# A change to a kernel

A Trainium2 kernel in raw Bass. Each change is traced through the code before it is run; then its result is given, and at the end why.

## The inputs

From the reference program:

~~~python
kernel_name = 'mk_adj_preln_d2_adj_r2_2b9f6e'
~~~

The reference program's inputs, by name, type and shape:

~~~text
x: float32 [3327, 256]
adj: float32 [3327, 3327]
L0_gnn_W_sa: float32 [256, 256]
L0_gnn_a_sa: float32 [1, 512]
L0_gnn_W_gcnb: float32 [256, 256]
L0_gnn_b_gcnb: float32 [256]
L0_gnn_Wa: float32 [1, 512]
L0_gnn_ba: float32 [1]
L0_gnn_Wb: float32 [1, 512]
L0_gnn_bb: float32 [1]
L1_gnn_W: float32 [256, 256]
L1_gnn_b: float32 [256]
~~~

## The kernel

This version passes the check below. Parts that the changes do not touch are left out, as marked.

~~~python
from contextlib import ExitStack
import concourse.bass as bass
from concourse import mybir
F32 = mybir.dt.float32
F16 = mybir.dt.float16
BF16 = mybir.dt.bfloat16
U32 = mybir.dt.uint32
ALU = mybir.AluOpType
ACT = mybir.ActivationFunctionType
P = 128
QUAD = 32
LN_EPS = 1e-5
SUM_EPS = 1e-5
SLOPE = 0.01
def gnn_kernel(nc, x, adj, W_sa, a_sa, W_g, b_g, Wa, ba, Wb, bb, W1, b1, out):
    N, D = x.shape
    PAIRS = -(-N // (2 * P))
    TILES = 2 * PAIRS
    QN = TILES * QUAD
    HALVES = D // P
    LAST = PAIRS - 1
    RING = 8
    LAG = 6
    ONE, G0, T0, HIW = D, D + 2, 2 * D + 2, 2 * D + 4
    LOW = 2 * D + 2
    GROUPS = [(0, 2), (2, 4), (4, 8), (8, PAIRS)]
    BATCHES = [(0, 1), (1, 2), (2, 4), (4, 6), (6, 8), (8, PAIRS)]
    CHUNKS = [(0, 6), (6, PAIRS)]
    NC = len(CHUNKS)
    ORDER = [LAST - 1, LAST] + list(range(LAST - 1))
    def chunk_of(u):
        return [c for c, (a, b) in enumerate(CHUNKS) if a <= u < b][0]
    def batch_of(i):
        return [n for n, (a, b) in enumerate(BATCHES) if a <= i < b][0]
    def group_of(i):
        return [g for g, (a, b) in enumerate(GROUPS) if a <= i < b][0]
    with ExitStack() as ctx:
        def sb(name, shape, dt=F32):
            return ctx.enter_context(nc.sbuf_tensor(name, shape, dt))
        def ps(name, banks=1):
# ... lines 41 to 51 stand in the diff
        Z = sb("Z", [P, RING, 2, 2 * P])
        E2 = sb("E2", [P, RING, 2, 2 * P], BF16)
        srw = sb("srw", [P, TILES, 6])
        sr99 = sb("sr99", [P, TILES])
        sr01 = sb("sr01", [P, TILES])
        el = sb("el", [P, TILES])
# ... lines 58 to 67 left out
        hTh = sb("hTh", [P, 2, HALVES, 2 * P], F16)
        hTl = sb("hTl", [P, 2, HALVES, 2 * P], F16)
        ident = sb("ident", [P, P])
# ... lines 71 to 77 stand in the diff
        wabs = sb("wabs", [P, 4])
        wmax0 = sb("wmax0", [P, 4])
        wmax = sb("wmax", [P, 4])
        winv = sb("winv", [P, 4])
        wh = sb("wh", [P, HALVES, 2 * D], F16)
# ... lines 83 to 91 stand in the diff
        rsg = sb("rsg", [P, 2])
        zg = sb("zg", [P, 2, 2])
# ... lines 94 to 97 left out
        ub = sb("ub", [P, 2, D])
        wm = sb("wm", [P, 2, D])
        wx = sb("wx", [P, 2, D])
        late = sb("late", [P, 8, D])
        wsg = [late[:, 0:2], late[:, 2:4]]
        w1 = late[:, 4:6]
        arep = late[:, 6:8].rearrange("p k d -> p (k d)")
        hp = late[:, 0:2]
        hpw = late[:, 2:4]
        osb = [late[:, 4:6], late[:, 6:8]]
# ... lines 108 to 113 stand in the diff
        pw = ps("pw")
        dn = accA[1]
        def bank(t, e):
            return t[:, 512 * e:512 * e + 512]
        x_in = [sem(f"x_in{g}") for g in range(len(GROUPS))]
        wsg_in = sem("wsg_in")
# ... lines 120 to 123 left out
        w1_in = sem("w1_in")
        bias_in = sem("bias_in")
        rep_in = sem("rep_in")
# ... lines 127 to 145 left out
        hTh_ok = sem("hTh_ok")
        hTl_ok = sem("hTl_ok")
# ... lines 148 to 156 stand in the diff
        lo_ok = sem("lo_ok")
        th_ok = sem("th_ok")
# ... lines 159 to 166 left out
        adj_in = [sem(f"adj_in{c}") for c in range(NC)]
        tr_ok = sem("tr_ok")
# ... lines 169 to 180 left out
        ub_ok = sem("ub_ok")
# ... lines 182 to 190 left out
        hT1_ps = sem("hT1_ps")
        hT1h_ok = sem("hT1h_ok")
# ... lines 193 to 211 stand in the diff
        def load_x(engine, g, quadrants=range(4)):
            u0, u1 = GROUPS[g]
            for b in quadrants:
                full = u1 if (b < 3 or u1 < PAIRS) else PAIRS - 1
                src = bass.AP(x.tensor, (QN * b + 64 * u0) * D, [[2 * D, QUAD], [64 * D, full - u0], [1, 2 * D]])
                dst = xs[32 * b:32 * b + 32, 2 * u0:2 * full, :].rearrange("p (u v) d -> p u (v d)", v=2)
                engine.dma_start(dst, src).then_inc(x_in[g], 16)
                if full < u1:
                    r0 = QN * b + 64 * full
                    src = bass.AP(x.tensor, r0 * D, [[2 * D, QUAD - 1], [1, 2 * D]])
                    dst = xs[96:96 + QUAD - 1, 2 * full:2 * u1, :].rearrange("p v d -> p (v d)")
                    engine.dma_start(dst, src).then_inc(x_in[g], 16)
                    src = bass.AP(x.tensor, (N - 1) * D, [[D, 1], [1, D]])
                    engine.dma_start(xs[P - 1:P, 2 * full, :], src).then_inc(x_in[g], 16)
        def x_count(g):
            return 16 * (4 if g < len(GROUPS) - 1 else 6)
# ... lines 228 to 240 stand in the diff
            sp.wait_ge(pads, 2)
# ... lines 242 to 261 stand in the diff
            pool.memset(ones[:], 1.0).then_inc(consts, 1)
            pool.memset(halfs[:], -0.5).then_inc(consts, 1)
            pool.memset(epss[:], LN_EPS).then_inc(consts, 1)
            pool.memset(HI[:, :, ONE:G0], 1.0).then_inc(consts, 1)
            pool.wait_ge(id0, 1)
            pool.affine_select(out=ident[:], in_=ident[:], compare_op=ALU.not_equal, fill=1.0, base=0,
                               pattern=[[-1, P]], channel_multiplier=1).then_inc(consts, 1)
            def load_adj(m, c):
                u0, u1 = CHUNKS[c]
                if m >= 1:
                    pool.wait_ge(tr_ok, NC * (m - 1) + c + 1)
                if m == LAST:
                    pool.memset(stage[:, 1, 3, 64 * u0:64 * u1], 0.0).then_inc(padrow, 1)
                    pool.wait_ge(padrow, c + 1)
                for b in range(4):
                    w0, w1_ = 64 * u0, min(64 * u1, QN if b < 3 else QN - 1)
                    base = m * 64 * N + QN * b + w0
                    if m < LAST:
                        src = bass.AP(adj.tensor, base, [[2 * N, QUAD], [N, 2], [QN * N, 4], [1, w1_ - w0]])
                        pool.dma_start(stage[32 * b:32 * b + 32, :, :, w0:w1_], src).then_inc(adj_in[c], 16)
                        continue
                    for e, r0, r1, rows in ((0, 0, 4, QUAD), (1, 0, 3, QUAD), (1, 3, 4, QUAD - 1)):
                        src = bass.AP(adj.tensor, base + (e + r0 * QN) * N,
                                      [[2 * N, rows], [QN * N, r1 - r0], [1, w1_ - w0]])
                        pool.dma_start(stage[32 * b:32 * b + rows, e, r0:r1, w0:w1_], src).then_inc(adj_in[c], 16)
            def inv_stds(n):
                a, b = BATCHES[n]
                pool.wait_ge(stats, b)
                pool.tensor_tensor(ve[:, a:b], mv[:, a:b, :, 1], epss[:, 0:b - a], ALU.add).then_inc(vplus, 1)
                pool.wait_ge(vplus, n + 1)
                pool.tensor_tensor(rstd[:, a:b], ve[:, a:b], halfs[:, 0:b - a], ALU.pow).then_inc(rstd_ok, 1)
# ... lines 293 to 303 stand in the diff
                pool.wait_ge(srw_ok, i + 1)
                pool.wait_ge(winv_ok, 1)
                tiles = slice(2 * i, 2 * i + 2)
                if i >= 1:
                    pool.wait_ge(tc_ok, i)
                pool.tensor_scalar(tcol[:], srw[:, tiles, 4:6], winv[:, 2:3], None, ALU.mult).then_inc(tcol_ok, 1)
                pool.wait_ge(tcol_ok, i + 1)
                pool.tensor_copy(HI[:, tiles, T0:HIW], tcol[:]).then_inc(th_ok, 1)
                pool.wait_ge(th_ok, i + 1)
                pool.tensor_tensor(LO[:, tiles, 2 * D:LOW], tcol[:], HI[:, tiles, T0:HIW],
                                   ALU.subtract).then_inc(tc_ok, 1)
# ... lines 315 to 329 left out
            def with_bias(m):
# ... lines 331 to 335 left out
                for e in range(2):
                    ins = pool.tensor_scalar(wm[:, e], bgrep[:], gate[:, e, 1:2], None, ALU.mult)
                ins.then_inc(bgb_ok, 1)
                pool.wait_ge(bgb_ok, m + 1)
                pool.wait_ge(ub_ok, 2 * m + 2)
                pool.tensor_tensor(wm[:], wm[:], ub[:], ALU.add).then_inc(bg_ok, 1)
            def residual(m):
                pool.wait_ge(wx_ok, m + 1)
                pool.tensor_scalar(wx[:], wx[:], 0.5, 0.5, ALU.mult, ALU.add).then_inc(half_ok, 1)
                pool.wait_ge(half_ok, m + 1)
                tiles = slice(2 * m, 2 * m + 2)
                pool.tensor_tensor(xs[:, tiles], xs[:, tiles], wx[:], ALU.add).then_inc(x1_ok, 1)
            def inv_std1(m):
                pool.wait_ge(stats1, m + 1)
# ... lines 350 to 358 stand in the diff
            for m in range(1, PAIRS):
                residual(m - 1)
                if m + 3 <= LAST:
# ... lines 362 to 382 stand in the diff
            for k in range(PAIRS):
# ... lines 384 to 390 stand in the diff
            act.wait_ge(consts, 5)
            act.activation(unused[:], halfs[:, 0, 0:1], ACT.Exp)
            def norm(i):
                act.wait_ge(x_in[group_of(i)], x_count(group_of(i)))
                act.wait_ge(nmr_ok, batch_of(i) + 1)
                if i >= 2:
                    act.wait_ge(hT_ps, i - 1)
                for e in range(2):
                    act.activation(hf[:, i % 2, e], xs[:, 2 * i + e], ACT.Relu, bias=nmr[:, i, e:e + 1],
                                   scale=rstd[:, i, e:e + 1]).then_inc(hf_ok, 1)
            def turned(i):
# ... lines 402 to 404 left out
                act.activation(hTh[:, i % 2].rearrange("p h n -> p (h n)"), tp[:], ACT.Copy).then_inc(hTh_ok, 1)
                act.activation(hT[:, i % 2].rearrange("p h n -> p (h n)"), tp[:], ACT.Copy).then_inc(hT_ok, 1)
            def first_weights(k):
                act.wait_ge(winv_ok, 1 if k < 2 else 2)
                src = wsg[k] if k < 2 else w1
                dst = wh[:, :, k * D:(k + 1) * D] if k < 2 else w1h[:]
                act.activation(dst, src, ACT.Copy, scale=winv[:, (0, 1, 3)[k]:(0, 1, 3)[k] + 1]).then_inc(whi_ok, 1)
            def first_halves(i):
                act.wait_ge(dn_ps, i + 1)
                src = dn[:].rearrange("p (e k d) -> p e k d", e=2, k=2)
# ... lines 415 to 427 stand in the diff
                    act.wait_ge(unit_done, n - RING + 1)
                for v in range(2):
                    t = 2 * u + v
                    ins = act.activation(Z[:, n % RING, v], slw[:, m], ACT.Relu, bias=sr99[:, t:t + 1],
                                         scale=1.0 - SLOPE)
                ins.then_inc(pl_ok, 1)
            def expo(m, u):
                n = m * PAIRS + u
                act.wait_ge(pl_ok, n + 1)
                for v in range(2):
                    t = 2 * u + v
                    ins = act.activation(Z[:, n % RING, v], Z[:, n % RING, v], ACT.Exp, bias=sr01[:, t:t + 1],
                                         scale=-1.0)
                ins.then_inc(exp_ok, 1)
            def gate_exp(m):
                act.wait_ge(zg_ok, m + 1)
                act.activation(eg[:], zg[:], ACT.Exp, scale=-1.0).then_inc(eg_ok, 1)
            def gated_b(m):
# ... lines 446 to 453 stand in the diff
                if m >= 1:
                    act.wait_ge(x1_ok, m)
                act.activation(wx[:], wm[:], ACT.Tanh, scale=0.5).then_inc(wx_ok, 1)
            def norm1(m):
# ... lines 458 to 460 left out
                for e in range(2):
                    act.activation(hf[:, 0, e], xs[:, 2 * m + e], ACT.Relu, bias=nmr[:, m, e:e + 1],
                                   scale=rstd[:, m, e:e + 1]).then_inc(hf1_ok, 1)
            def turned1(m):
                act.wait_ge(hT1_ps, m + 1)
                act.wait_ge(dn1_ps, m) if m else act.wait_ge(dn_ps, PAIRS)
# ... lines 467 to 479 stand in the diff
                if s + 2 < PAIRS:
                    norm(s + 2)
                if 0 <= s - 4 < PAIRS:
                    expo(0, s - 4)
                if s < PAIRS:
# ... lines 485 to 495 stand in the diff
            for m in range(1, PAIRS):
                for u in range(PAIRS + 1):
# ... lines 498 to 518 left out
            norm1(LAST)
            turned1(LAST)
# ... lines 521 to 526 stand in the diff
                    act.dma_start(dst, osb[k % 2].rearrange("p e d -> p (e d)")).then_inc(o_out[k % 2], 16)
                    return
                dst = bass.AP(out.tensor, m * (64 * D), [[QN * D, 3], [2 * D, QUAD], [1, 2 * D]])
                act.dma_start(dst, osb[k % 2][0:96].rearrange("p e d -> p (e d)")).then_inc(o_out[k % 2], 16)
                dst = bass.AP(out.tensor, (3 * QN + 64 * m) * D, [[2 * D, QUAD - 1], [1, 2 * D]])
                act.dma_start(dst, osb[k % 2][96:P - 1].rearrange("p e d -> p (e d)")).then_inc(o_out[k % 2], 16)
                dst = bass.AP(out.tensor, (N - 1) * D, [[D, 1], [1, D]])
                act.dma_start(dst, osb[k % 2][P - 1:P, 0]).then_inc(o_out[k % 2], 16)
            for k in range(PAIRS):
                store_out(k)
            act.wait_ge(o_out[0], out_count(LAST, 0))
            act.wait_ge(o_out[1], out_count(LAST, 1))
        @block.tensor
        def _(pe):
            def transposes(dst, src):
                for h in range(HALVES):
                    for e in range(2):
                        ins = pe.transpose(dst[:, (2 * h + e) * P:(2 * h + e + 1) * P],
                                           src[:, e, h * P:(h + 1) * P], ident[:])
                return ins
            def turn(i):
                pe.wait_ge(hf_ok, 2 * i + 2)
                if i >= 1:
                    pe.wait_ge(hT_ok, i)
                transposes(tp, hf[:, i % 2]).then_inc(hT_ps, 1)
            def keep_busy(n):
                for _ in range(n):
                    pe.matmul(accA[0][:, 0:2 * P], ones[:].bitcast(BF16)[:, 0:P], ones[:].bitcast(BF16), start=True,
                              stop=True)
            def turn_weights():
                pe.wait_ge(wrows_in, 32)
                pe.transpose(pw[:, 0:8], wrows[:], ident[0:8, 0:8]).then_inc(wturn, 1)
            def project(i):
                if i == 0:
                    pe.wait_ge(wprep, 2 * HALVES)
# ... lines 562 to 577 stand in the diff
                pe.wait_ge(hTl_ok, i + 1)
                for e in range(2):
# ... lines 580 to 582 left out
                    for h in range(HALVES):
                        pe.matmul(bank(dn, e), hTh[:, i % 2, h, rows], wh[:, h], start=(h == 0), stop=False)
                        pe.matmul(bank(dn, e), hTh[:, i % 2, h, rows], wl[:, h], start=False, stop=False)
                        ins = pe.matmul(bank(dn, e), hTl[:, i % 2, h, rows], wh[:, h], start=False,
                                        stop=(h == HALVES - 1))
                ins.then_inc(dn_ps, 1)
# ... lines 589 to 592 left out
            def neighbours(m, u):
                if u in [a for a, _ in CHUNKS]:
                    pe.wait_ge(tr_ok, NC * m + chunk_of(u) + 1)
                if u == 0 and m >= 2:
                    pe.wait_ge(ub_ok, 2 * (m - 1))
# ... lines 598 to 602 left out
                for v in range(2):
# ... lines 604 to 612 stand in the diff
                n = m * PAIRS + u
# ... lines 614 to 620 left out
                for v in range(2):
                    t = 2 * u + v
                    for e in range(2):
# ... lines 624 to 626 left out
                        dst = bank(accE, e)
                        pe.matmul(dst[:, 0:D + 1], zhi, HI[:, t, 0:D + 1], start=(t == 0), stop=False)
                        pe.matmul(dst[:, 0:D], zhi, LO[:, t, 0:D], start=False, stop=False)
                        ins = pe.matmul(dst[:, 0:D + 1], zlo, HI[:, t, 0:D + 1], start=False,
                                        stop=(t == TILES - 1))
                ins.then_inc(unit_done, 1)
# ... lines 633 to 635 left out
                transposes(tp, hf[:, 0]).then_inc(hT1_ps, 1)
# ... lines 637 to 644 stand in the diff
                for e in range(2):
                    rows = slice(e * P, (e + 1) * P)
                    dst = pw[:, e * D:(e + 1) * D]
                    for h in range(HALVES):
                        pe.matmul(dst, hTh[:, 0, h, rows], w1h[:, h], start=(h == 0), stop=False)
                        pe.matmul(dst, hTh[:, 0, h, rows], w1l[:, h], start=False, stop=False)
                        ins = pe.matmul(dst, hTl[:, 0, h, rows], w1h[:, h], start=False, stop=(h == HALVES - 1))
                ins.then_inc(dn1_ps, 1)
            SETS = [accA[1], accA[0], accE]
            def pooled(k, u):
                m = ORDER[k]
                if u == 0:
                    if k == 0:
                        pe.wait_ge(ub_ok, 2 * LAST)
                    elif k == 1:
                        pe.wait_ge(ub_ok, 2 * PAIRS)
# ... lines 661 to 696 stand in the diff
                    spread_weights(3, 4, 2)
# ... lines 698 to 701 left out
                if s + 1 < PAIRS:
                    project(s + 1)
# ... lines 704 to 719 left out
            for u in range(PAIRS):
                unit(LAST, u)
                if u >= 4:
                    pooled(0, u - 4)
                if u == 11:
                    dense1(LAST - 2)
            pooled(0, 9)
            turn1(LAST - 1)
            for u in range(4):
                pooled(1, u)
# ... lines 730 to 750 stand in the diff
            dve.memset(xs[96:P, TILES - 1, :], 0.0).then_inc(pads, 1)
            dve.memset(bias6[:, 0:1], 0.0)
            dve.memset(bias6[:, 3:6], 0.0).then_inc(bias_pad, 1)
            def row_stats(i):
                dve.wait_ge(x_in[group_of(i)], x_count(group_of(i)))
                if i >= 2:
                    dve.wait_ge(stats, i - 1)
                for e in range(2):
                    ins = dve.bn_stats(bst[:, i % 2, e], xs[:, 2 * i + e])
                ins.then_inc(bnr, 1)
                dve.wait_ge(bnr, i + 1)
                for e in range(2):
                    ins = dve.bn_aggr(mv[:, i, e], bst[:, i % 2, e])
                ins.then_inc(stats, 1)
            def minus_mean(n):
                a, b = BATCHES[n]
                dve.wait_ge(rstd_ok, n + 1)
                dve.scalar_tensor_tensor(out=nmr[:, a:b], in0=mv[:, a:b, :, 0], scalar=-1.0, in1=rstd[:, a:b],
                                         op0=ALU.mult, op1=ALU.mult).then_inc(nmr_ok, 1)
            def score_weights():
                dve.wait_ge(wsg_in, 32)
                dve.wait_ge(arep_in, 16)
                for h in range(HALVES):
                    for k, dst in enumerate((w6[:, 3, h:h + 1], w6[:, 0, h:h + 1])):
# ... lines 775 to 786 stand in the diff
                ins.then_inc(wdiag_ok, 1)
            def scales(k0, k1, done):
                dve.wait_ge(wspread, done)
                dve.tensor_reduce(out=wmax0[:, k0:k1],
                                  in_=accE[:, 0:(k1 - k0) * P].rearrange("p (k n) -> p k n", k=k1 - k0),
                                  axis=mybir.AxisListType.X, op=ALU.max).then_inc(wmax_c, 1)
                dve.wait_ge(wmax_c, 2 * done - 1)
                dve.tensor_scalar(wmax[:, k0:k1], wmax0[:, k0:k1], 1e-30, None, ALU.max).then_inc(wmax_c, 1)
                dve.wait_ge(wmax_c, 2 * done)
                dve.reciprocal(winv[:, k0:k1], wmax[:, k0:k1]).then_inc(winv_ok, 1)
# ... lines 797 to 805 left out
            def turned_second(i):
                dve.wait_ge(hTh_ok, i + 1)
                dve.wait_ge(hT_ok, i + 1)
                dve.tensor_tensor(hTl[:, i % 2], hT[:, i % 2], hTh[:, i % 2], ALU.subtract).then_inc(hTl_ok, 1)
# ... lines 810 to 824 left out
            def turn_adj(m, c):
                u0, u1 = CHUNKS[c]
# ... lines 827 to 834 left out
                for e in range(2):
                    src = stage[:, e].bitcast(U32).rearrange("p b (u r) -> p b u r", r=QUAD)[:, :, u0:u1]
                    dst = adjT[m % 2][:, u0:u1, e].rearrange("p u (b c) v -> p b u (c v)", b=4).bitcast(U32)
                    ins = dve.transpose(dst, src)
                ins.then_inc(tr_ok, 1)
            def mask(m, u):
                n = m * PAIRS + u
                dve.wait_ge(exp_ok, n + 1)
                dve.wait_ge(tr_ok, NC * m + chunk_of(u) + 1)
                rows = adjT[m % 2][:, u].rearrange("p e i v -> p v (e i)")
                dve.tensor_tensor(Z[:, n % RING], rows, Z[:, n % RING], ALU.mult).then_inc(mask_ok, 1)
            def split(m, u):
# ... lines 847 to 849 left out
                dve.tensor_tensor(E2[:, n % RING], Z[:, n % RING], hi, ALU.subtract).then_inc(e2_ok, 1)
# ... lines 851 to 857 stand in the diff
            def gates(m):
                dve.wait_ge(eg_ok, m + 1)
                dve.tensor_scalar(eg1[:], eg[:], 1.0, None, ALU.add).then_inc(gate_c, 1)
                dve.wait_ge(gate_c, m + 1)
                if m >= 1:
                    dve.wait_ge(ub_ok, 2 * m)
                    dve.wait_ge(bg_ok, m)
                dve.reciprocal(gate[:], eg1[:]).then_inc(gate_ok, 1)
                dve.wait_ge(gate_ok, m + 1)
                dve.tensor_tensor(gscale[:], gate[:], bass.AP(wmax[:].tensor, 0, [[4, P], [0, 2], [1, 2]]),
                                  ALU.mult).then_inc(gscale_ok, 1)
            def row_sums(m):
# ... lines 870 to 872 left out
                for e in range(2):
                    ins = dve.scalar_tensor_tensor(out=ssum[:, e:e + 1], in0=el[:, 2 * m + e:2 * m + e + 1],
# ... lines 875 to 886 left out
            def row_stats1(m):
                dve.wait_ge(x1_ok, m + 1)
                for e in range(2):
                    ins = dve.bn_stats(bst[:, 0, e], xs[:, 2 * m + e])
                ins.then_inc(bnr1, 1)
                dve.wait_ge(bnr1, m + 1)
                for e in range(2):
                    ins = dve.bn_aggr(mv[:, m, e], bst[:, 0, e])
                ins.then_inc(stats1, 1)
            def minus_mean1(m):
                dve.wait_ge(rstd1_ok, m + 1)
                dve.scalar_tensor_tensor(out=nmr[:, m], in0=mv[:, m, :, 0], scalar=-1.0, in1=rstd[:, m],
                                         op0=ALU.mult, op1=ALU.mult).then_inc(nmr1_ok, 1)
            def turned_second1(m):
                dve.wait_ge(hT1h_ok, m + 1)
                dve.tensor_tensor(hTl[:, 0].rearrange("p h n -> p (h n)"), tp[:],
                                  hTh[:, 0].rearrange("p h n -> p (h n)"), ALU.subtract).then_inc(hT1l_ok, 1)
# ... lines 904 to 928 stand in the diff
            for s in range(PAIRS + 4):
                if s < PAIRS:
                    take_scores(s)
                if s in (0, 1, 2, 5):
                    minus_mean({0: 2, 1: 3, 2: 4, 5: 5}[s])
                if s + 1 < PAIRS:
                    turned_second(s + 1)
                if s < PAIRS:
                    second_halves(s)
                for j in (2 * s + 4, 2 * s + 5):
                    if j < PAIRS:
# ... lines 940 to 946 stand in the diff
                    second_weights(2)
# ... lines 948 to 983 left out
            second_halves1(LAST - 1)
# ... lines 985 to 1017 stand in the diff
    import numpy as _np
# ... lines 1019 to 1032 left out
~~~

## The check

Each version is built for the chip and then run in the instruction-level simulator with its race detector on. The run must end, and the outputs must be finite and agree with the reference within bounds. A version can fail by a data race, a semaphore race, a deadlock, NaN or inf, wrong values, a read of memory that it has not written, or a refusal by the build. The simulator fills memory that was never written with NaN and refuses most reads of bytes that still belong to an earlier tile.

## Change 1, to the kernel above

~~~diff
--- before.py
+++ after.py
@@ -41,11 +41,12 @@
             return ctx.enter_context(nc.psum_tensor(name, [P, banks * 512], F32))
         def sem(name):
             return ctx.enter_context(nc.semaphore(name))
+        sl_store = nc.dram_tensor("sl_store", [PAIRS, 2 * P], F32, kind="Internal").ap()
         adjT_store = nc.dram_tensor("adjT_store", [PAIRS, P, PAIRS * 256], U32, kind="Internal").ap()
         xs = sb("xs", [P, TILES, D])
         HI = sb("HI", [P, TILES, HIW], F16)
         LO = sb("LO", [P, TILES, LOW], F16)
-        HI1 = sb("HI1", [P, TILES, D + 2], F16)
+        HI1 = sb("HI1", [P, TILES, D], F16)
         LO1 = sb("LO1", [P, TILES, D], F16)
         stage = sb("stage", [P, 2, 4, QN], BF16)
         adjT = [sb(f"adjT{k}", [P, PAIRS, 2, P, 2], BF16) for k in range(2)]
@@ -71,7 +72,6 @@
         w6 = sb("w6", [P, 6, HALVES])
         bias6 = sb("bias6", [P, 6])
         wrows = sb("wrows", [8, P])
-        diag = sb("diag", [P, 2, P])
         ones = sb("ones", [P, P])
         bgrep = sb("bgrep", [P, D])
         b1rep = sb("b1rep", [P, D])
@@ -83,9 +83,11 @@
         wl = sb("wl", [P, HALVES, 2 * D], F16)
         w1h = sb("w1h", [P, HALVES, D], F16)
         w1l = sb("w1l", [P, HALVES, D], F16)
-        degm = sb("degm", [P, 2])
-        drp = sb("drp", [P, 2])
-        drw = sb("drw", [P, 2])
+        degs = sb("degs", [P, TILES])
+        degm = sb("degm", [P, TILES])
+        drp = sb("drp", [P, TILES])
+        drw = sb("drw", [P, TILES])
+        selfw = sb("selfw", [P, TILES])
         tcol = sb("tcol", [P, 2, 2])
         ssum = sb("ssum", [P, 2])
         rs = sb("rs", [P, 2])
@@ -108,6 +110,8 @@
         prod = [wm[:, 0], wm[:, 1], wx[:, 0], wx[:, 1]]
         wdiag = ub[:].rearrange("p e d -> p (e d)").rearrange("p (k n) -> p k n", k=4)
         slw = LO1[:].rearrange("p (m e) d -> p m (e d)", e=2).bitcast(F32)
+        adj1 = [adjT[1][:], adjT[0][:],
+                stage[:].rearrange("p e b q -> p (e b q)").rearrange("p (u e i v) -> p u e i v", u=PAIRS, e=2, v=2)]
         accE = ps("accE", 2)
         accA = [ps("accA0", 2), ps("accA1", 2)]
         tp = ps("tp")
@@ -148,9 +152,8 @@
         proj = sem("proj")
         srw_ok = sem("srw_ok")
         sr99_ok = sem("sr99_ok")
-        diag_ok = sem("diag_ok")
-        wide = sem("wide")
-        sl_ok = sem("sl_ok")
+        sl_out = sem("sl_out")
+        sl_in = sem("sl_in")
         el_ok = sem("el_ok")
         dn_ps = sem("dn_ps")
         hi_ok = sem("hi_ok")
@@ -193,19 +196,19 @@
         hT1l_ok = sem("hT1l_ok")
         dn1_ps = sem("dn1_ps")
         hi1_ok = sem("hi1_ok")
-        one1_ok = sem("one1_ok")
         lo1_ok = sem("lo1_ok")
-        adj_ld = [[sem(f"adj_ld{c}_{b}") for b in range(2)] for c in range(NC)]
+        adj_ld = [[sem(f"adj_ld{c}_{b}") for b in range(3)] for c in range(NC)]
         part_done = [sem(f"part_done{c}") for c in range(NC)]
         hp_ok = sem("hp_ok")
         hpw_c = sem("hpw_c")
         hpw_ok = sem("hpw_ok")
         bgb_ok = sem("bgb_ok")
         tcol_ok = sem("tcol_ok")
-        deg_c = sem("deg_c")
+        degm_ok = sem("degm_ok")
         drp_ok = sem("drp_ok")
         drw_ok = sem("drw_ok")
-        pt_c = sem("pt_c")
+        selfw_ok = sem("selfw_ok")
+        tile_done = sem("tile_done")
         y_ok = sem("y_ok")
         o_ok = sem("o_ok")
         o_out = [sem("o_out0"), sem("o_out1")]
@@ -228,13 +231,12 @@
         def adj_count(m, c):
             return 16 * (4 * (m + 1) if m < LAST else 4 * LAST + 12)
         def out_count(k, b):
-            return 16 * sum(3 if ORDER[j] == LAST else 1 for j in range(k + 1) if j % 2 == b)
+            return 16 * sum({LAST: 3, LAST - 2: 2}.get(ORDER[j], 1) for j in range(k + 1) if j % 2 == b)
         block = ctx.enter_context(nc.Block())
         @block.sync
         def _(sp):
-            for k, w in enumerate((W_sa, W_g)):
-                sp.dma_start(wsg[k], w.rearrange("(h p) o -> p h o", p=P)).then_inc(wsg_in, 16)
-            load_x(sp, 0, (2, 3))
+            load_x(sp, 0, (0, 1))
+            sp.dma_start(wsg[0], W_sa.rearrange("(h p) o -> p h o", p=P)).then_inc(wsg_in, 16)
             for k, w in enumerate((ba, bb)):
                 sp.dma_start(bias6[:, 1 + k:2 + k], bass.AP(w.tensor, 0, [[0, P], [1, 1]])).then_inc(bias_in, 16)
             sp.wait_ge(wsg_in, 32)
@@ -242,20 +244,37 @@
             load_x(sp, 1)
             load_x(sp, 2)
             load_x(sp, 3)
-            sp.dma_start(w1, W1.rearrange("(h p) o -> p h o", p=P)).then_inc(w1_in, 16)
-            sp.dma_start(bgrep[:], bass.AP(b_g.tensor, 0, [[0, P], [1, D]])).then_inc(rep_in, 16)
-            sp.dma_start(b1rep[:], bass.AP(b1.tensor, 0, [[0, P], [1, D]])).then_inc(rep_in, 16)
-            for m in range(LAST - 1):
+            def spread_left(i):
+                sp.wait_ge(srw_ok, i + 1)
+                sp.dma_start(bass.AP(sl_store.tensor, 2 * P * i, [[1, P], [P, 2]]), srw[:, 2 * i:2 * i + 2, 3],
+                             allow_slow_non_contiguous=True).then_inc(sl_out, 16)
+                sp.wait_ge(sl_out, 16 * (i + 1))
+                if i >= 1:
+                    sp.wait_ge(sl_in, 16 * i)
+                sp.dma_start(slw[:, i], bass.AP(sl_store.tensor, 2 * P * i, [[0, P], [1, 2 * P]])).then_inc(sl_in, 16)
+            def keep_adj(m):
                 sp.wait_ge(tr_ok, NC * (m + 1))
                 sp.dma_start(adjT_store[m], adjT[m % 2][:].rearrange("p u e i v -> p (u e i v)").bitcast(U32)
                              ).then_inc(stored[m % 2], 16)
+            for i in range(PAIRS):
+                spread_left(i)
+                if i == 0:
+                    sp.dma_start(w1, W1.rearrange("(h p) o -> p h o", p=P)).then_inc(w1_in, 16)
+                    sp.dma_start(bgrep[:], bass.AP(b_g.tensor, 0, [[0, P], [1, D]])).then_inc(rep_in, 16)
+                    sp.dma_start(b1rep[:], bass.AP(b1.tensor, 0, [[0, P], [1, D]])).then_inc(rep_in, 16)
+                if i == 6:
+                    keep_adj(0)
+            for m in range(1, LAST - 1):
+                keep_adj(m)
             for b in range(2):
                 sp.wait_ge(stored[b], 16 * len(range(b, LAST - 1, 2)))
+            sp.wait_ge(tr_ok, NC * PAIRS)
             for k in range(2, PAIRS):
                 for c, (u0, u1) in enumerate(CHUNKS):
-                    sp.wait_ge(part_done[c], k - 1)
-                    dst = adjT[(k + 1) % 2][:, u0:u1].rearrange("p u e i v -> p (u e i v)").bitcast(U32)
-                    sp.dma_start(dst, adjT_store[ORDER[k], :, 256 * u0:256 * u1]).then_inc(adj_ld[c][k % 2], 16)
+                    if k >= 3:
+                        sp.wait_ge(part_done[c], k - 2)
+                    dst = adj1[k % 3][:, u0:u1].rearrange("p u e i v -> p (u e i v)").bitcast(U32)
+                    sp.dma_start(dst, adjT_store[ORDER[k], :, 256 * u0:256 * u1]).then_inc(adj_ld[c][k % 3], 16)
         @block.gpsimd
         def _(pool):
             pool.memset(ident[:], 0.0).then_inc(id0, 1)
@@ -293,11 +312,6 @@
             def score_parts(i):
                 pool.wait_ge(srw_ok, i + 1)
                 tiles = slice(2 * i, 2 * i + 2)
-                if i >= 1:
-                    pool.wait_ge(wide, i)
-                for e in range(2):
-                    ins = pool.tensor_scalar(diag[:, e], ident[:], srw[:, 2 * i + e, 3:4], None, ALU.mult)
-                ins.then_inc(diag_ok, 1)
                 pool.tensor_scalar(sr99[:, tiles], srw[:, tiles, 0], 1.0 - SLOPE, None, ALU.mult).then_inc(sr99_ok, 1)
                 pool.tensor_scalar(sr01[:, tiles], srw[:, tiles, 0], -SLOPE, None, ALU.mult).then_inc(sr99_ok, 1)
             def gate_columns(i):
@@ -350,9 +364,6 @@
                 pool.tensor_tensor(ve[:, m], mv[:, m, :, 1], epss[:, 0], ALU.add).then_inc(vplus1, 1)
                 pool.wait_ge(vplus1, m + 1)
                 pool.tensor_tensor(rstd[:, m], ve[:, m], halfs[:, 0], ALU.pow).then_inc(rstd1_ok, 1)
-            def one_column(m):
-                pool.wait_ge(el_ok, 1)
-                pool.memset(HI1[:, 2 * m:2 * m + 2, D:D + 2], 1.0).then_inc(one1_ok, 1)
             load_adj(3, 0)
             with_bias(0)
             load_adj(3, 1)
@@ -362,21 +373,23 @@
                     load_adj(m + 3, 0)
                 inv_std1(m - 1)
                 with_bias(m)
-                one_column(m - 1)
                 if m + 3 <= LAST:
                     load_adj(m + 3, 1)
             residual(LAST)
             inv_std1(LAST)
-            one_column(LAST)
             def self_term(k):
                 tiles = slice(2 * ORDER[k], 2 * ORDER[k] + 2)
                 if k < 2:
                     pool.wait_ge(lo1_ok, LAST + k)
                 if k >= 1:
                     pool.wait_ge(y_ok, 2 * k)
-                pool.tensor_tensor(hp, HI1[:, tiles, 0:D], LO1[:, tiles, :], ALU.add).then_inc(hp_ok, 1)
+                pool.tensor_tensor(hp, HI1[:, tiles, :], LO1[:, tiles, :], ALU.add).then_inc(hp_ok, 1)
                 pool.wait_ge(hp_ok, k + 1)
-                pool.tensor_scalar(hpw, hp, wmax[:, 3:4], None, ALU.mult).then_inc(hpw_c, 1)
+                pool.wait_ge(selfw_ok, 1)
+                for e in range(2):
+                    t = 2 * ORDER[k] + e
+                    ins = pool.tensor_scalar(hpw[:, e], hp[:, e], selfw[:, t:t + 1], None, ALU.mult)
+                ins.then_inc(hpw_c, 1)
                 pool.wait_ge(hpw_c, k + 1)
                 pool.tensor_tensor(hpw, hpw, bass.AP(b1rep[:].tensor, 0, [[D, P], [0, 2], [1, D]]),
                                    ALU.add).then_inc(hpw_ok, 1)
@@ -384,7 +397,8 @@
                 self_term(k)
         @block.scalar
         def _(act):
-            load_x(act, 0, (0, 1))
+            load_x(act, 0, (2, 3))
+            act.dma_start(wsg[1], W_g.rearrange("(h p) o -> p h o", p=P)).then_inc(wsg_in, 16)
             for k, w in enumerate((Wa, Wb)):
                 act.dma_start(wrows[4 * k:4 * k + 4, :], w.rearrange("o (r p) -> (o r) p", p=P)).then_inc(wrows_in, 16)
             act.dma_start(arep, bass.AP(a_sa.tensor, 0, [[0, P], [1, 2 * D]])).then_inc(arep_in, 16)
@@ -415,13 +429,10 @@
                 for e in range(2):
                     dst = bass.AP(HI[:].tensor, (2 * i + e) * HIW, [[TILES * HIW, P], [G0, 2], [1, D]])
                     act.activation(dst, src[:, e], ACT.Copy).then_inc(hi_ok, 1)
-            def left(i):
-                act.wait_ge(wide, i + 1)
-                act.activation(slw[:, i], pw[:, 256:512], ACT.Copy).then_inc(sl_ok, 1)
             def leaky(m, u):
                 n = m * PAIRS + u
-                if n == 0:
-                    act.wait_ge(sl_ok, 1)
+                if u == 0:
+                    act.wait_ge(sl_in, 16 * (m + 1))
                 if m == 0:
                     act.wait_ge(sr99_ok, 2 * u + 2)
                 if n >= RING:
@@ -446,8 +457,10 @@
                 act.wait_ge(gscale_ok, m + 1)
                 if m >= 1:
                     act.wait_ge(bg_ok, m)
-                for e in range(2):
-                    act.activation(ub[:, e], bank(accA[m % 2], e)[:, 0:D], ACT.Copy,
+                act.activation(degs[:, 2 * m:2 * m + 2], accA[m % 2][:].rearrange("p (e n) -> p e n", e=2)[:, :, 0],
+                               ACT.Copy)
+                for e in range(2):
+                    act.activation(ub[:, e], bank(accA[m % 2], e)[:, 2:D + 2], ACT.Copy,
                                    scale=gscale[:, e, 1:2]).then_inc(ub_ok, 1)
             def half_tanh(m):
                 act.wait_ge(wm_ok, 2 * m + 2)
@@ -467,13 +480,13 @@
                 act.activation(hTh[:, 0].rearrange("p h n -> p (h n)"), tp[:], ACT.Copy).then_inc(hT1h_ok, 1)
             def first_halves1(m):
                 act.wait_ge(dn1_ps, m + 1)
-                act.activation(HI1[:, 2 * m:2 * m + 2, 0:D], pw[:].rearrange("p (e d) -> p e d", e=2),
+                act.activation(HI1[:, 2 * m:2 * m + 2, :], pw[:].rearrange("p (e d) -> p e d", e=2),
                                ACT.Copy).then_inc(hi1_ok, 1)
             norm(0)
-            norm(1)
             turned(0)
             first_weights(0)
             first_weights(1)
+            norm(1)
             for s in range(PAIRS + 5):
                 if s + 1 < PAIRS:
                     turned(s + 1)
@@ -485,11 +498,9 @@
                     first_halves(s)
                 if 0 <= s - 3 < PAIRS:
                     leaky(0, s - 3)
-                if s < PAIRS:
-                    left(s)
                 if s == 5:
                     first_weights(2)
-            act.wait_ge(sl_ok, PAIRS)
+            act.wait_ge(srw_ok, PAIRS)
             act.activation(el[:], srw[:, :, 3], ACT.Exp, scale=SLOPE).then_inc(el_ok, 1)
             gate_exp(0)
             gated_b(0)
@@ -521,6 +532,12 @@
             first_halves1(LAST)
             def store_out(k):
                 m = ORDER[k]
+                if k == LAST:
+                    for e in range(2):
+                        act.wait_ge(o_ok, k + 1 + e)
+                        dst = bass.AP(out.tensor, (m * 64 + e) * D, [[QN * D, 4], [2 * D, QUAD], [1, D]])
+                        act.dma_start(dst, osb[k % 2][:, e]).then_inc(o_out[k % 2], 16)
+                    return
                 act.wait_ge(o_ok, k + 1)
                 if m < LAST:
                     dst = bass.AP(out.tensor, m * (64 * D), [[QN * D, 4], [2 * D, QUAD], [1, 2 * D]])
@@ -562,16 +579,12 @@
                     pe.wait_ge(w6_ok, 2)
                 pe.wait_ge(hT_ok, i + 1)
                 if i >= 1:
-                    pe.wait_ge(sl_ok, i)
+                    pe.wait_ge(srw_ok, i)
                 for e in range(2):
                     for h in range(HALVES):
                         ins = pe.matmul(pw[:, 6 * e:6 * e + 6], hT[:, i % 2, h, e * P:(e + 1) * P], w6[:, :, h],
                                         start=(h == 0), stop=(h == HALVES - 1))
                 ins.then_inc(proj, 1)
-            def widen(i):
-                pe.wait_ge(diag_ok, i + 1)
-                pe.matmul(pw[:, 256:512], ones[:], diag[:].rearrange("p e n -> p (e n)"), start=True,
-                          stop=True).then_inc(wide, 1)
             def dense(i):
                 if i == 0:
                     pe.wait_ge(wlo_ok, 2)
@@ -604,9 +617,9 @@
                     t = 2 * u + v
                     for e in range(2):
                         w = adjT[m % 2][:, u, e, :, v]
-                        dst = bank(accA[m % 2], e)[:, 0:D + 2]
-                        pe.matmul(dst, w, HI[:, t, G0:HIW], start=(t == 0), stop=False)
-                        ins = pe.matmul(dst, w, LO[:, t, D:LOW], start=False, stop=(t == TILES - 1))
+                        dst = bank(accA[m % 2], e)
+                        pe.matmul(dst[:, 0:D + 4], w, HI[:, t, ONE:HIW], start=(t == 0), stop=False)
+                        ins = pe.matmul(dst[:, 2:D + 4], w, LO[:, t, D:LOW], start=False, stop=(t == TILES - 1))
                 if u == LAST:
                     ins.then_inc(a_done, 1)
             def unit(m, u):
@@ -637,8 +650,7 @@
             def dense1(m):
                 if m == 0:
                     pe.wait_ge(wlo_ok, 3)
-                    pe.wait_ge(sl_ok, PAIRS)
-                    pe.wait_ge(sr99_ok, 2 * PAIRS)
+                    pe.wait_ge(srw_ok, PAIRS)
                 else:
                     pe.wait_ge(lo1_ok, m)
                 pe.wait_ge(hT1l_ok, m + 1)
@@ -661,36 +673,46 @@
                     elif k == 2:
                         pe.wait_ge(wm_ok, 2 * PAIRS)
                     else:
-                        pe.wait_ge(pt_c, k - 2)
+                        pe.wait_ge(y_ok, 2 * (k - 2))
                 if k >= 2 and u in [a for a, _ in CHUNKS]:
-                    pe.wait_ge(adj_ld[chunk_of(u)][k % 2], 16 * (k // 2))
-                if k < 2:
+                    pe.wait_ge(adj_ld[chunk_of(u)][k % 3], 16 * ((k - 2) // 3 + 1))
+                if k < 3:
                     pe.wait_ge(lo1_ok, u + 1)
-                    pe.wait_ge(one1_ok, u + 1)
                 for v in range(2):
                     t = 2 * u + v
                     for e in range(2):
-                        w = adjT[(k + 1) % 2][:, u, e, :, v]
-                        dst = bank(SETS[k % 3], e)
-                        pe.matmul(dst[:, 0:D + 1], w, HI1[:, t, 0:D + 1], start=(t == 0), stop=False)
-                        ins = pe.matmul(dst[:, 0:D], w, LO1[:, t, :], start=False, stop=(t == TILES - 1))
+                        w = adj1[k % 3][:, u, e, :, v]
+                        dst = bank(SETS[k % 3], e)[:, 0:D]
+                        pe.matmul(dst, w, HI1[:, t, :], start=(t == 0), stop=False)
+                        ins = pe.matmul(dst, w, LO1[:, t, :], start=False, stop=(t == TILES - 1))
                 if u + 1 in [b for _, b in CHUNKS]:
                     ins.then_inc(part_done[chunk_of(u)], 1)
+            def pooled_tile(k, e):
+                if e == 0:
+                    pe.wait_ge(y_ok, 2 * (k - 2))
+                for u in range(PAIRS):
+                    if e == 0 and u in [a for a, _ in CHUNKS]:
+                        pe.wait_ge(adj_ld[chunk_of(u)][k % 3], 16 * ((k - 2) // 3 + 1))
+                    for v in range(2):
+                        t = 2 * u + v
+                        w = adj1[k % 3][:, u, e, :, v]
+                        dst = bank(SETS[k % 3], e)[:, 0:D]
+                        pe.matmul(dst, w, HI1[:, t, :], start=(t == 0), stop=False)
+                        ins = pe.matmul(dst, w, LO1[:, t, :], start=False, stop=(t == TILES - 1))
+                ins.then_inc(tile_done, 1)
             pe.wait_ge(consts, 5)
             keep_busy(16)
             turn_weights()
-            keep_busy(10)
+            keep_busy(8)
             spread_weights(0, 3, 1)
-            keep_busy(10)
+            keep_busy(4)
             turn(0)
-            keep_busy(6)
-            turn(1)
-            project(0)
+            keep_busy(16)
             for s in range(PAIRS):
                 dense(s)
-                if s < 2:
-                    keep_busy(4)
-                widen(s)
+                if s == 0:
+                    turn(1)
+                    project(0)
                 if s + 2 < PAIRS:
                     turn(s + 2)
                 if s == 4:
@@ -730,21 +752,24 @@
             dense1(LAST - 1)
             for u in range(4, 10):
                 pooled(1, u)
-            pooled(0, LAST - 2)
-            pooled(1, LAST - 2)
+            for u in range(2):
+                pooled(2, u)
             turn1(LAST)
-            pooled(0, LAST - 1)
-            pooled(1, LAST - 1)
+            for u in range(2, 5):
+                pooled(2, u)
             dense1(LAST)
-            for u in range(6):
+            for u in range(5, 8):
                 pooled(2, u)
-            pooled(0, LAST)
-            pooled(1, LAST)
-            for u in range(6, PAIRS):
+            for k in range(2):
+                for u in range(10, PAIRS):
+                    pooled(k, u)
+            for u in range(8, PAIRS):
                 pooled(2, u)
-            for k in range(3, PAIRS):
+            for k in range(3, LAST):
                 for u in range(PAIRS):
                     pooled(k, u)
+            for e in range(2):
+                pooled_tile(LAST, e)
         @block.vector
         def _(dve):
             dve.memset(stage[96:P, :, :, QN - 1:QN], 0.0).then_inc(pads, 1)
@@ -775,12 +800,13 @@
                         dve.tensor_tensor_reduce(out=prod[2 * h + k], in0=wsg[0][:, h, :],
                                                  in1=arep[:, k * D:(k + 1) * D], scale=1.0, scalar=0.0, op0=ALU.mult,
                                                  op1=ALU.add, accum_out=dst).then_inc(wprep, 1)
-            def largest(k0, k1, done):
+            def largest(k0, k1):
                 for k in range(k0, k1):
                     src = [wsg[0].rearrange("p h d -> p (h d)"), wsg[1].rearrange("p h d -> p (h d)"),
                            w6[:, 4:6, :].rearrange("p k h -> p (k h)"), w1.rearrange("p h d -> p (h d)")][k]
                     dve.tensor_reduce(out=wabs[:, k:k + 1], in_=src, axis=mybir.AxisListType.X, op=ALU.max,
                                       apply_absolute_value=True).then_inc(wabs_ok, 1)
+            def on_diagonal(k0, k1):
                 dve.wait_ge(wabs_ok, k1)
                 for k in range(k0, k1):
                     ins = dve.tensor_scalar(wdiag[:, k], ident[:], wabs[:, k:k + 1], None, ALU.mult)
@@ -851,7 +877,7 @@
             def gate_args(m):
                 dve.wait_ge(a_done, m + 1)
                 for e in range(2):
-                    ins = dve.scalar_tensor_tensor(out=zg[:, e], in0=bank(accA[m % 2], e)[:, D:D + 2],
+                    ins = dve.scalar_tensor_tensor(out=zg[:, e], in0=bank(accA[m % 2], e)[:, D + 2:D + 4],
                                                    scalar=wmax[:, 2:3], in1=srw[:, 2 * m + e, 1:3], op0=ALU.mult,
                                                    op1=ALU.add)
                 ins.then_inc(zg_ok, 1)
@@ -904,25 +930,27 @@
             def second_halves1(m):
                 dve.wait_ge(hi1_ok, m + 1)
                 dve.tensor_tensor(LO1[:, 2 * m:2 * m + 2, :], pw[:].rearrange("p (e d) -> p e d", e=2),
-                                  HI1[:, 2 * m:2 * m + 2, 0:D], ALU.subtract).then_inc(lo1_ok, 1)
+                                  HI1[:, 2 * m:2 * m + 2, :], ALU.subtract).then_inc(lo1_ok, 1)
             def gate_weights():
                 dve.wait_ge(wturn, 1)
                 rows = pw[:, 0:8].rearrange("p (k r) -> p k r", k=2)
                 dve.tensor_copy(w6[:, 4:6, :], rows[:, :, 0:2]).then_inc(w6_ok, 1)
                 dve.tensor_copy(w6[:, 1:3, :], rows[:, :, 2:4]).then_inc(w6_ok, 1)
                 dve.wait_ge(w6_ok, 2)
+            row_stats(0)
             gate_weights()
             dve.wait_ge(wsg_in, 32)
-            largest(0, 3, 1)
-            row_stats(0)
+            largest(0, 2)
+            minus_mean(0)
+            largest(2, 3)
+            on_diagonal(0, 3)
+            row_stats(1)
             scales(0, 3, 1)
-            minus_mean(0)
-            row_stats(1)
-            score_weights()
-            minus_mean(1)
+            turned_second(0)
             second_weights(0)
             second_weights(1)
-            turned_second(0)
+            minus_mean(1)
+            score_weights()
             row_stats(2)
             row_stats(3)
             turns = {3: (0, 0), 4: (0, 1), 7: (1, 0), 8: (1, 1)}
@@ -940,7 +968,8 @@
                         row_stats(j)
                 if s == 3:
                     dve.wait_ge(w1_in, 16)
-                    largest(3, 4, 2)
+                    largest(3, 4)
+                    on_diagonal(3, 4)
                 if s == 4:
                     scales(3, 4, 2)
                 if s == 6:
@@ -985,33 +1014,48 @@
             minus_mean1(LAST)
             turned_second1(LAST)
             second_halves1(LAST)
+            def degrees():
+                dve.wait_ge(ub_ok, 2 * PAIRS)
+                dve.tensor_scalar(degm[:], degs[:], 1.0, None, ALU.max).then_inc(degm_ok, 1)
+                dve.wait_ge(degm_ok, 1)
+                dve.reciprocal(drp[:], degm[:]).then_inc(drp_ok, 1)
+                dve.wait_ge(drp_ok, 1)
+                dve.tensor_scalar(drw[:], drp[:], wmax[:, 3:4], None, ALU.mult).then_inc(drw_ok, 1)
+                dve.tensor_scalar(selfw[:], drp[:], 1.0, wmax[:, 3:4], ALU.add, ALU.mult).then_inc(selfw_ok, 1)
+                dve.wait_ge(drw_ok, 1)
+            def pooled_out(k, e):
+                t = 2 * ORDER[k] + e
+                dve.scalar_tensor_tensor(out=[wx, wm][k % 2][:, e], in0=bank([accA[1], accA[0], accE][k % 3], e)[:, 0:D],
+                                         scalar=drw[:, t:t + 1], in1=hpw[:, e], op0=ALU.mult,
+                                         op1=ALU.add).then_inc(y_ok, 1)
             def output(k):
                 m = ORDER[k]
-                acc = [accA[1], accA[0], accE][k % 3]
                 dve.wait_ge(part_done[NC - 1], k + 1)
-                dve.wait_ge(hp_ok, k + 1)
-                for e in range(2):
-                    dve.tensor_scalar(degm[:, e:e + 1], bank(acc, e)[:, D:D + 1], 1.0, None,
-                                      ALU.max).then_inc(deg_c, 1)
-                dve.tensor_tensor(wm[:], acc[:].rearrange("p (e n) -> p e n", e=2)[:, :, 0:D], hp,
-                                  ALU.add).then_inc(pt_c, 1)
-                dve.wait_ge(deg_c, 2 * k + 2)
-                dve.reciprocal(drp[:], degm[:]).then_inc(drp_ok, 1)
-                dve.wait_ge(drp_ok, k + 1)
-                dve.tensor_scalar(drw[:], drp[:], wmax[:, 3:4], None, ALU.mult).then_inc(drw_ok, 1)
-                dve.wait_ge(drw_ok, k + 1)
-                dve.wait_ge(pt_c, k + 1)
                 dve.wait_ge(hpw_ok, k + 1)
-                for e in range(2):
-                    dve.scalar_tensor_tensor(out=wx[:, e], in0=wm[:, e], scalar=drw[:, e:e + 1], in1=hpw[:, e],
-                                             op0=ALU.mult, op1=ALU.add).then_inc(y_ok, 1)
+                if k >= 2:
+                    dve.wait_ge(o_ok, k - 1)
+                for e in range(2):
+                    pooled_out(k, e)
                 dve.wait_ge(y_ok, 2 * k + 2)
                 if k >= 2:
                     dve.wait_ge(o_out[k % 2], out_count(k - 2, k % 2))
-                dve.scalar_tensor_tensor(out=osb[k % 2], in0=wx[:], scalar=0.0, in1=xs[:, 2 * m:2 * m + 2],
+                dve.scalar_tensor_tensor(out=osb[k % 2], in0=[wx, wm][k % 2][:], scalar=0.0, in1=xs[:, 2 * m:2 * m + 2],
                                          op0=ALU.max, op1=ALU.add).then_inc(o_ok, 1)
-            for k in range(PAIRS):
+            def output_tile(k, e):
+                dve.wait_ge(tile_done, e + 1)
+                dve.wait_ge(hpw_ok, k + 1)
+                dve.wait_ge(o_ok, k - 1)
+                pooled_out(k, e)
+                dve.wait_ge(y_ok, 2 * k + 1 + e)
+                dve.wait_ge(o_out[k % 2], out_count(k - 2, k % 2))
+                dve.scalar_tensor_tensor(out=osb[k % 2][:, e], in0=[wx, wm][k % 2][:, e], scalar=0.0,
+                                         in1=xs[:, 2 * ORDER[k] + e],
+                                         op0=ALU.max, op1=ALU.add).then_inc(o_ok, 1)
+            degrees()
+            for k in range(LAST):
                 output(k)
+            for e in range(2):
+                output_tile(LAST, e)
 _INS = ['x', 'adj', 'L0_gnn_W_sa', 'L0_gnn_a_sa', 'L0_gnn_W_gcnb', 'L0_gnn_b_gcnb', 'L0_gnn_Wa', 'L0_gnn_ba',
         'L0_gnn_Wb', 'L0_gnn_bb', 'L1_gnn_W', 'L1_gnn_b']
 def kernel(**inputs):
~~~

### Trace

1. Hunks in order.
 - Names: `sl_store` in DRAM; `HI1` narrows to D; `diag` goes; `degs`, `degm`, `drp`, `drw`, `selfw` are [P, TILES]; `adj1` is `adjT[1]`, `adjT[0]` and a view of `stage`.
 - Semaphores: `diag_ok`, `wide`, `sl_ok`, `one1_ok`, `deg_c`, `pt_c` go; `sl_out`, `sl_in`, `degm_ok`, `selfw_ok`, `tile_done` and a third `adj_ld` per chunk come.
 - sync: x quadrants and `wsg` split anew; `spread_left`; `keep_adj`; loads over three buffers.
 - gpsimd: no diagonal, no `one_column`; `hpw` uses `selfw`.
 - scalar: `left` gone, `degs` copied, `ub` from column 2, `norm(1)` later, last store in two.
 - tensor: `widen` gone, accA gets D+4 columns, `pooled` is D wide, `pooled_tile`, new start and tail order.
 - vector: start order, `largest` split, `degrees`, new outputs.

2. Sizes. The line `if u == 11: dense1(LAST - 2)` sits in a loop whose last `pooled(0, u - 4)` is followed by `pooled(0, 9)`, so PAIRS = 13, LAST = 12, TILES = 26, QN = 832. The stage has 2·4·832 = 6656 bf16; the view needs 13·2·128·2 = 6656. It fits. `diag` gives back 1024 bytes and `HI1` 104, against five columns of at most 104 bytes, so SBUF use falls.

3. Left scores. `spread_left(i)` waits `srw_ok` i+1, writes p + 128e from `srw[:, 2i+e, 3]`, waits `sl_out` 16(i+1), then broadcasts 256 floats into `slw[:, i]`. The layout (e, j) is the one `diag` gave. Can two DMAs mix on one count? `sl_out` is waited before the read, and `sl_in` 16i before the next. The Trainium skill says only the full increment shows landing; each wait here is full. `leaky(m, 0)` waits 16(m+1): 16, 112 at m = 6, 208 at m = 12, matching `slw[:, m]`. The aliased `LO1` pair m is written after the chain through `leaky(m)`, so it also follows that DMA.

4. Could sync block on `keep_adj(0)` at i = 6? It needs `tr_ok` 2. The vector `turns` give (0,0) at s = 3 and (0,1) at s = 4, before `take_scores(6)`. `w1` is issued after `spread_left(0)`, needing only `take_scores(0)`; vector waits for `w1_in` at s = 3. No cycle.

5. `pw`. The only reader left during projection is the vector score read, which raises `srw_ok`; `project(i)` waits i and `dense1(0)` waits 13. The dropped `sr99_ok` wait concerned SBUF columns that `dense1` does not touch. The scalar `el` now waits `srw_ok` 13 directly.

6. Start order. Vector: `row_stats(0)`, gate weights, `largest(0,2)` (`wabs_ok` 2), `minus_mean(0)` needing `rstd_ok` 1 from `stats` 1, `largest(2,3)` (3), diagonal waiting 3, `scales`. PE spreads, then `turn(0)` needs `hf_ok` 2, which needs `nmr_ok` 1. Scalar `turned(0)` then serves `turned_second(0)`; `first_weights` serve `second_weights`. `minus_mean(1)` then frees `norm(1)`, already past `first_weights(1)`. PE `dense(0)` needs `wlo_ok` 2 and `hTl_ok` 1; `turn(1)` needs `hf_ok` 4; `project(0)` needs `wprep` 4 from `score_weights`. Then `take_scores(0)` precedes `minus_mean(2)`, which frees `norm(2)`. It runs through.

7. Is `hT` overwritten too early with `project(0)` moved? `turned(2)` follows `turn(2)`, issued after `project(0)` and `dense(0)`; the skill page on TensorE says matmuls complete in order. `wsg_in` still totals 32 and `x_in[0]` 64.

8. accA columns. `HI[ONE:HIW]` is D+4 wide: ones at 0 and 1, G at 2..D+1, T at D+2..D+3. `LO[D:LOW]` is D+2 wide onto 2..D+3. Gate reads `D + 2:D + 4`, `ub` reads `2:D + 2`, degree reads 0. 260 floats fit a bank. The first HI matmul with start covers every column. The pad weights are zero, and `HI` ones are set under `consts`.

9. `degs` copy: it follows `gscale_ok`, hence `a_done` and the vector read of accA. Is accA reused before it ends? The next writer waits `ub_ok`, raised by later scalar instructions; that queue is strict FIFO. All 26 columns exist when `degrees` waits `ub_ok` 26. `drp`, `drw` and `selfw` each follow a wait on their input.

10. Algebra. Old: (acc + hp)·drp·w + hp·w + b. New: acc·drp·w + hp·(drp+1)·w + b. Equal. The degree is the same row sum of adjacency as the old `HI1` column.

11. Three buffers. k = 0 reads `adjT[1]`, holding pair 11 = `ORDER[0]`; k = 1 reads `adjT[0]`, pair 12. k = 2 loads stage after `tr_ok` 26, so all transposes from it are done, and after all `stored`. k = 3 waits `part_done` 1, k = 4 waits 2, k = 12 waits 10, each the previous user k−3. Part ends occur in order 0, 1, 2 for both chunks: `pooled(0,5)`, `pooled(1,5)`, `pooled(2,5)`, then `pooled(0,12)`, `pooled(1,12)`, `pooled(2,12)`. Loads per slot: k = 2 needs 16, 5 needs 32, 11 needs 64; formula 16((k−2)//3+1) agrees, and k = 3, 4 give 16, 12 gives 64. Mask readers of `adjT[1]` finished before `unit(11)`, which precedes `pooled(0)`.

12. Early `pooled(2, 0)`: it waits `wm_ok` 26, whose producers need `unit(12)`, already issued; `residual(LAST)`, which `turn1(LAST)` needs, lies downstream of it. The vector instructions before could wait for `dense1(LAST - 1)`, which is also earlier on PE. The lines of the wm producer are left out, but its result feeds tanh and residual, so it cannot need `turn1(LAST)`. `lo1_ok` up to 8 is met before pair 12. `pooled(0..1, 10..12)` come after `dense1(LAST)`, as lo1_ok 13 requires.

13. PSUM reuse: k ≥ 3 waits `y_ok` 2(k−2), both reads of k−3; k = 12 waits 20, output 9. `pooled_tile(12, 0)` and `(12, 1)` use different banks, so the vector read of bank 0 meets no PE write there. `tile_done` 1 and 2 match.

14. SBUF reuse in outputs. `wx`/`wm` alternate; writing at k waits `o_ok` k−1, the final read of k−2. At k = 0, 1 the earlier tanh and residual reads precede `x1_ok`, seen in `row_stats1(LAST)`. `hpw` is rewritten after `y_ok` 2k; hp after `hpw_c` and that wait. Output waits y before `osb`. `o_ok` is 12 after k = 11, then 13, 14; scalar waits k+1+e = 13, 14. `ORDER[12]` = 10 = LAST−2, two DMAs, 32 in `out_count`; rows 64·10 + e + 2q match.

15. Legality. The score DMA has 4-byte runs, slow but permitted by its flag; whether the builder takes that flag the Trainium skill does not say. No gpsimd instruction gains a PSUM operand. Nothing printed still uses a removed name.

16. Weighing: no fault was found. The riskiest new access is the k = 2 load into `stage`, closed by `sp.wait_ge(tr_ok, NC * PAIRS)`. The rest of the risk is in unseen lines and the DMA flag. The forecast is a pass.

Verdict before the run: it passes the check (chance of passing: 85 in 100).

### Result

The version passed the check. It also gave the right result on a Trainium2 chip.

## Why change 1 passed

A near version failed with a data race:

~~~text
RaceCondition: Single-core race (core 0)
WRITE(wx) without proper synchronization with prior op READ(wx) which is DVE instruction #772, but this WRITE is only synchronized with DVE instructions through #771.
Prior Instruction I-9767 : DVE TensorScalarPtr wait:S[y_ok]>=2 out=[dt.float32@late_set+1024:[[2048, 128], [1, 512]]] in=[dt.float32@wx_set:[[512, 128], [1, 512]], 0, dt.float32@xs_set+5632:[[6656, 128], [1, 512]]] op0=AluOpType.max reverse0=False op1=AluOpType.add reverse1=False apply_transpose=False is_tensor_scalar_addr=False is_scalar_tensor_tensor=True is_tensor_tensor_scan=False negate_second_output=False  update:S[o_ok]++1
[cut]
~~~

From that version to this one:

~~~diff
--- before.py
+++ after.py
@@ -1026,5 +1026,5 @@
             def pooled_out(k, e):
                 t = 2 * ORDER[k] + e
-                dve.scalar_tensor_tensor(out=wx[:, e], in0=bank([accA[1], accA[0], accE][k % 3], e)[:, 0:D],
+                dve.scalar_tensor_tensor(out=[wx, wm][k % 2][:, e], in0=bank([accA[1], accA[0], accE][k % 3], e)[:, 0:D],
                                          scalar=drw[:, t:t + 1], in1=hpw[:, e], op0=ALU.mult,
                                          op1=ALU.add).then_inc(y_ok, 1)
@@ -1033,4 +1033,6 @@
                 dve.wait_ge(part_done[NC - 1], k + 1)
                 dve.wait_ge(hpw_ok, k + 1)
+                if k >= 2:
+                    dve.wait_ge(o_ok, k - 1)
                 for e in range(2):
                     pooled_out(k, e)
@@ -1038,13 +1040,15 @@
                 if k >= 2:
                     dve.wait_ge(o_out[k % 2], out_count(k - 2, k % 2))
-                dve.scalar_tensor_tensor(out=osb[k % 2], in0=wx[:], scalar=0.0, in1=xs[:, 2 * m:2 * m + 2],
+                dve.scalar_tensor_tensor(out=osb[k % 2], in0=[wx, wm][k % 2][:], scalar=0.0, in1=xs[:, 2 * m:2 * m + 2],
                                          op0=ALU.max, op1=ALU.add).then_inc(o_ok, 1)
             def output_tile(k, e):
                 dve.wait_ge(tile_done, e + 1)
                 dve.wait_ge(hpw_ok, k + 1)
+                dve.wait_ge(o_ok, k - 1)
                 pooled_out(k, e)
                 dve.wait_ge(y_ok, 2 * k + 1 + e)
                 dve.wait_ge(o_out[k % 2], out_count(k - 2, k % 2))
-                dve.scalar_tensor_tensor(out=osb[k % 2][:, e], in0=wx[:, e], scalar=0.0, in1=xs[:, 2 * ORDER[k] + e],
+                dve.scalar_tensor_tensor(out=osb[k % 2][:, e], in0=[wx, wm][k % 2][:, e], scalar=0.0,
+                                         in1=xs[:, 2 * ORDER[k] + e],
                                          op0=ALU.max, op1=ALU.add).then_inc(o_ok, 1)
             degrees()
~~~

The easiest place to break is scratch reuse in the output stage. `output(k)` ends with a read of scratch that raises `o_ok`, and the next `pooled_out` writes scratch on the same vector queue.

In the near version every k used `wx`. The message's read waits `y_ok` >= 2, writes `osb[0]` (`late_set+1024`) and reads xs from 5632 = 22·256, the tiles of `ORDER[0]` = 11. So it is k = 0. The unsynchronized write is likely `pooled_out(1, 0)`: the message does not name that instruction, but says it is ordered only through #771, while the read is #772.

The passing version writes `[wx, wm][k % 2][:, e]`, so k = 1 uses `wm`. The next write of `wx`, at k = 2, follows `dve.wait_ge(o_ok, k - 1)`, which is `o_ok` >= 1, raised by that very read. `output_tile` waits 11 at k = 12, the final read of k = 10.

The first use of `wm` at k = 1 follows `x1_ok`, seen in `row_stats1(LAST)`: tanh read `wm` before the residual.

The rule is the checker's, from the message: a write after a read on the vector engine must be synchronized with the DVE instructions through that read. The Trainium skill calls the vector queue strict FIFO and measures only same-engine read-after-write as stale, so harm on a chip from the near version is not run.

The trace in hindsight. The forecast was right. Step 14 decided it: it names the alternation of `wx` and `wm` and the wait `o_ok` k−1, exactly the lines in which the near version differs. Step 12 rested on left-out lines for the producer of `wm_ok`, and step 6 on the left-out body of `take_scores`. Step 9 took strict FIFO on the scalar engine as enough for the `degs` copy, which raises no semaphore of its own; the simulator accepted this and the chip's result was right. The doubt in step 15 about the flag `allow_slow_non_contiguous` is settled: the build took it. Step 16 named the `stage` load as riskiest; its wait held too.

To carry over. When waits between output steps are thinned out and one scratch tile serves successive steps on one engine, check that each rewrite follows a wait or an explicit drain that covers the last read of that buffer, or that buffers alternate with such a wait two steps back.
